# Normalisation work moved from the vector to the scalar engine in the second and third norm phases, with a separate semaphore for the constants and a later wait for the parameters

A Trainium2 kernel in raw Bass, reviewed for correctness before it was run.

## The reference

~~~python
import numpy as np
import jax
import jax.numpy as jnp
def _softmax(x, axis=-1):
    return jax.nn.softmax(x, axis=axis)
def _gelu(x):
    return jax.nn.gelu(x, approximate=True)
def _silu(x):
    return jax.nn.silu(x)
def _sigmoid(x):
    return jax.nn.sigmoid(x)
def _layernorm(x, axis=-1, eps=1e-05):
    m = jnp.mean(x, axis=axis, keepdims=True)
    v = jnp.var(x, axis=axis, keepdims=True)
    return (x - m) / jnp.sqrt(v + eps)
def _scatter_add(tgt, idx, src, axis=0):
    return tgt.at[idx].add(src)
def _segment_sum(src, seg, n):
    return jax.ops.segment_sum(src, seg, n)
kernel_name = 'mk_seq_preln_d1_jaxref_r8_15c86d'
def setup_inputs(seed: int=0):
    np.random.seed(seed)
    _w = jnp.asarray
    def _L0_attn_setup():
        import jax, jax.numpy as jnp
        import numpy as np
        DIM = 128
        DIM_INNER = 192
        BATCH = 4
        SEQ = 512
        def log_g(x):
            return jnp.where(x >= 0, jnp.log(jax.nn.relu(x) + 0.5), -jax.nn.softplus(-x))
        def associative_scan_log(log_coeffs, log_values):
            a_star = jnp.cumsum(log_coeffs, axis=1)
            log_h0_plus_b = jax.lax.cumlogsumexp(log_values - a_star, axis=1)
            return a_star + log_h0_plus_b
        def _reference_tuple_inner(x, W_hg, b_hg, W_out, b_out, h0):
            seq_len = x.shape[1]
            hg = jnp.einsum('bsd,ed->bse', x, W_hg) + b_hg
            hidden, gate = jnp.split(hg, 2, axis=-1)
            log_coeffs = -jax.nn.softplus(gate)
            log_z = -jax.nn.softplus(-gate)
            log_values = log_z + log_g(hidden)
            prev_log_hidden = jnp.broadcast_to(log_g(h0)[None, None, :], (x.shape[0], 1, h0.shape[0]))
            log_values = jnp.concatenate([prev_log_hidden, log_values], axis=1)
            log_coeffs = jnp.pad(log_coeffs, ((0, 0), (1, 0), (0, 0)))
            log_out = associative_scan_log(log_coeffs, log_values)
            out = jnp.exp(log_out[:, -seq_len:])
            next_hidden = out[:, -1:]
            next_log_hidden = log_out[:, -1:]
            y = jnp.einsum('bsd,ed->bse', out, W_out) + b_out
            return (y, next_hidden, next_log_hidden)
        key = jax.random.key(seed)
        ks = jax.random.split(key, 6)
        s_in = 1.0 / np.sqrt(DIM)
        s_out = 1.0 / np.sqrt(DIM_INNER)
        return {'x': jax.random.normal(ks[0], (BATCH, SEQ, DIM), jnp.float32), 'W_hg': jax.random.normal(ks[1], (2 * DIM_INNER, DIM), jnp.float32) * s_in, 'b_hg': jnp.zeros((2 * DIM_INNER,), jnp.float32), 'W_out': jax.random.normal(ks[2], (DIM, DIM_INNER), jnp.float32) * s_out, 'b_out': jnp.zeros((DIM,), jnp.float32), 'h0': jax.random.normal(ks[3], (DIM_INNER,), jnp.float32)}
    _L0_attn_in = _L0_attn_setup()
    def _L0_ffn_setup():
        import jax, jax.numpy as jnp
        import numpy as np
        B, S, D, H, E, F, K = (2, 128, 128, 16, 8, 512, 2)
        EPS = 1e-05
        def _layernorm(x, g, b):
            mu = jnp.mean(x, axis=-1, keepdims=True)
            var = jnp.mean(jnp.square(x - mu), axis=-1, keepdims=True)
            return (x - mu) * jax.lax.rsqrt(var + EPS) * g + b
        key = jax.random.key(seed)
        ks = jax.random.split(key, 12)
        w = lambda k, shape: jax.random.normal(k, shape, dtype=jnp.float32) * 0.02
        return {'x': jax.random.normal(ks[0], (B, S, D), dtype=jnp.float32), 'ln1_g': jnp.ones((D,), jnp.float32), 'ln1_b': jnp.zeros((D,), jnp.float32), 'ln2_g': jnp.ones((D,), jnp.float32), 'ln2_b': jnp.zeros((D,), jnp.float32), 'Wq': w(ks[1], (D, D)), 'Wk': w(ks[2], (D, D)), 'Wv': w(ks[3], (D, D)), 'Wo': w(ks[4], (D, D)), 'Wg': w(ks[5], (D, E)), 'W1': w(ks[6], (E, D, F)), 'b1': jnp.zeros((E, F), jnp.float32), 'W2': w(ks[7], (E, F, D)), 'b2': jnp.zeros((E, D), jnp.float32)}
    _L0_ffn_in = _L0_ffn_setup()
    _d = {'L0_attn_x': _L0_attn_in['x'], 'L0_attn_W_hg': _L0_attn_in['W_hg'], 'L0_attn_b_hg': _L0_attn_in['b_hg'], 'L0_attn_W_out': _L0_attn_in['W_out'], 'L0_attn_b_out': _L0_attn_in['b_out'], 'L0_attn_h0': _L0_attn_in['h0'], 'L0_ffn_ln1_g': _L0_ffn_in['ln1_g'], 'L0_ffn_ln1_b': _L0_ffn_in['ln1_b'], 'L0_ffn_ln2_g': _L0_ffn_in['ln2_g'], 'L0_ffn_ln2_b': _L0_ffn_in['ln2_b'], 'L0_ffn_Wq': _L0_ffn_in['Wq'], 'L0_ffn_Wk': _L0_ffn_in['Wk'], 'L0_ffn_Wv': _L0_ffn_in['Wv'], 'L0_ffn_Wo': _L0_ffn_in['Wo'], 'L0_ffn_Wg': _L0_ffn_in['Wg'], 'L0_ffn_W1': _L0_ffn_in['W1'], 'L0_ffn_b1': _L0_ffn_in['b1'], 'L0_ffn_W2': _L0_ffn_in['W2'], 'L0_ffn_b2': _L0_ffn_in['b2']}
    _x0 = _d['L0_attn_x']
    _d['L0_attn_x'] = jax.random.normal(jax.random.fold_in(jax.random.key(seed), 1), (32, 256, 128), dtype=_x0.dtype)
    del _x0
    return _d
def reference(L0_attn_x, L0_attn_W_hg, L0_attn_b_hg, L0_attn_W_out, L0_attn_b_out, L0_attn_h0, L0_ffn_ln1_g, L0_ffn_ln1_b, L0_ffn_ln2_g, L0_ffn_ln2_b, L0_ffn_Wq, L0_ffn_Wk, L0_ffn_Wv, L0_ffn_Wo, L0_ffn_Wg, L0_ffn_W1, L0_ffn_b1, L0_ffn_W2, L0_ffn_b2):
    def _L0_attn_ref(x, W_hg, b_hg, W_out, b_out, h0):
        import jax, jax.numpy as jnp
        import numpy as np
        DIM = 128
        DIM_INNER = 192
        BATCH = 4
        SEQ = 512
        def log_g(x):
            return jnp.where(x >= 0, jnp.log(jax.nn.relu(x) + 0.5), -jax.nn.softplus(-x))
        def associative_scan_log(log_coeffs, log_values):
            a_star = jnp.cumsum(log_coeffs, axis=1)
            log_h0_plus_b = jax.lax.cumlogsumexp(log_values - a_star, axis=1)
            return a_star + log_h0_plus_b
        def _reference_tuple_inner(x, W_hg, b_hg, W_out, b_out, h0):
            seq_len = x.shape[1]
            hg = jnp.einsum('bsd,ed->bse', x, W_hg) + b_hg
            hidden, gate = jnp.split(hg, 2, axis=-1)
            log_coeffs = -jax.nn.softplus(gate)
            log_z = -jax.nn.softplus(-gate)
            log_values = log_z + log_g(hidden)
            prev_log_hidden = jnp.broadcast_to(log_g(h0)[None, None, :], (x.shape[0], 1, h0.shape[0]))
            log_values = jnp.concatenate([prev_log_hidden, log_values], axis=1)
            log_coeffs = jnp.pad(log_coeffs, ((0, 0), (1, 0), (0, 0)))
            log_out = associative_scan_log(log_coeffs, log_values)
            out = jnp.exp(log_out[:, -seq_len:])
            next_hidden = out[:, -1:]
            next_log_hidden = log_out[:, -1:]
            y = jnp.einsum('bsd,ed->bse', out, W_out) + b_out
            return (y, next_hidden, next_log_hidden)
        return _reference_tuple_inner(x, W_hg, b_hg, W_out, b_out, h0)[0]
    def _L0_ffn_ref(x, ln1_g, ln1_b, ln2_g, ln2_b, Wq, Wk, Wv, Wo, Wg, W1, b1, W2, b2):
        import jax, jax.numpy as jnp
        import numpy as np
        B, S, D, H, E, F, K = (2, 128, 128, 16, 8, 512, 2)
        EPS = 1e-05
        def _layernorm(x, g, b):
            mu = jnp.mean(x, axis=-1, keepdims=True)
            var = jnp.mean(jnp.square(x - mu), axis=-1, keepdims=True)
            return (x - mu) * jax.lax.rsqrt(var + EPS) * g + b
        Bb, Ss, Dd = x.shape
        Dh = Dd // H
        h = _layernorm(x, ln1_g, ln1_b)
        q = (h @ Wq).reshape(Bb, Ss, H, Dh)
        k = (h @ Wk).reshape(Bb, Ss, H, Dh)
        v = (h @ Wv).reshape(Bb, Ss, H, Dh)
        scores = jnp.einsum('bqhd,bkhd->bhqk', q, k) / jnp.sqrt(jnp.float32(Dh))
        attn = jax.nn.softmax(scores, axis=-1)
        ctx = jnp.einsum('bhqk,bkhd->bqhd', attn, v).reshape(Bb, Ss, Dd)
        x = x + ctx @ Wo
        m = _layernorm(x, ln2_g, ln2_b)
        xt = m.reshape(-1, Dd)
        T = xt.shape[0]
        probs = jax.nn.softmax(xt @ Wg, axis=-1)
        wts, idx = jax.lax.top_k(probs, K)
        wts = wts / jnp.sum(wts, axis=-1, keepdims=True)
        h1 = jax.nn.gelu(jnp.einsum('td,edf->etf', xt, W1) + b1[:, None, :])
        ye = jnp.einsum('etf,efd->etd', h1, W2) + b2[:, None, :]
        sel = ye[idx, jnp.arange(T)[:, None], :]
        moe_out = jnp.sum(wts[..., None] * sel, axis=1).reshape(Bb, Ss, Dd)
        return x + moe_out
    x = L0_attn_x
    x = x + _L0_attn_ref(_layernorm(x, axis=-1), L0_attn_W_hg, L0_attn_b_hg, L0_attn_W_out, L0_attn_b_out, L0_attn_h0)
    x = x + _L0_ffn_ref(_layernorm(x, axis=-1), L0_ffn_ln1_g, L0_ffn_ln1_b, L0_ffn_ln2_g, L0_ffn_ln2_b, L0_ffn_Wq, L0_ffn_Wk, L0_ffn_Wv, L0_ffn_Wo, L0_ffn_Wg, L0_ffn_W1, L0_ffn_b1, L0_ffn_W2, L0_ffn_b2)
    return x
_drawn_inputs = setup_inputs
def setup_inputs(seed=0):
    import zlib
    import numpy as np
    out = dict(_drawn_inputs(seed))
    spreads = {'L0_attn_b_hg': (0.0, 0.1),
     'L0_attn_b_out': (0.0, 0.1),
     'L0_ffn_ln1_g': (1.0, 0.6),
     'L0_ffn_ln1_b': (0.0, 0.8),
     'L0_ffn_ln2_g': (1.0, 0.6),
     'L0_ffn_ln2_b': (0.0, 0.8),
     'L0_ffn_b1': (0.0, 0.8),
     'L0_ffn_b2': (0.0, 0.28)}
    factors = {'L0_attn_h0': 3.165,
     'L0_ffn_Wq': 8.0,
     'L0_ffn_Wk': 8.0,
     'L0_ffn_Wv': 3.4,
     'L0_ffn_Wo': 3.972,
     'L0_ffn_W1': 3.478,
     'L0_ffn_W2': 3.185}
    for name, (base, spread) in spreads.items():
        noise = np.random.default_rng([zlib.crc32(name.encode()), seed]).standard_normal(out[name].shape)
        drawn = base * np.exp(spread * noise) if base else spread * noise
        out[name] = jnp.asarray(drawn.astype(out[name].dtype))
    for name, factor in factors.items():
        out[name] = (out[name] * factor).astype(out[name].dtype)
    return out
~~~

## The kernel before

This version passed the check below.

Parts that the change does not touch are left out, as marked.

~~~python
from contextlib import ExitStack
import numpy as np
import concourse.bass as bass
from concourse import mybir
ALU = mybir.AluOpType
ACT = mybir.ActivationFunctionType
AX = mybir.AxisListType
F32 = mybir.dt.float32
F16 = mybir.dt.float16
I32 = mybir.dt.int32
U32 = mybir.dt.uint32
P = 128
D = 128
NB, SL = 32, 256
T = NB * SL
NT = T // P
NG = NT // 4
DI = 192
HC = DI // 2
H, DH = 16, 8
NE, F = 8, 512
FC = F // P
BS = 256
HB, HN, HG = NB // 2, NT // 2, NG // 2
HBLK = -(-(T // BS + NE - 1) // 4) * 4
NBLK = 2 * HBLK
EPS = 1e-5
MUL = 32.0
BIG = 3.0e38
C_ID = 0
C_MASK = C_ID + P
C_TRI = C_MASK + 5
C_KEY = C_TRI + P
C_END = C_KEY + NE
# ... lines 35 to 56 left out
def layer_kernel(nc, x, w_hg, b_hg, w_out, b_out, h0, g1, be1, g2, be2, wq, wk, wv, wo, wg, w1, b1,
                 w2, b2, const, const_sel, const_blk, out):
    x_tok = x.rearrange("b (m p) d -> p (b m) d", p=P)
    out_tok = out.rearrange("b (m p) d -> p (b m) d", p=P)
    xs = nc.dram_tensor("expert_in", (NBLK * BS, D), F32, kind="Internal").ap()
    ys = nc.dram_tensor("expert_out", (NBLK * BS, D), F32, kind="Internal").ap()
    ctx = ExitStack()
    with ctx:
        def sb(name, shape, dt=F32):
            return ctx.enter_context(nc.sbuf_tensor(name, shape, dt))
        def sem(name):
            return ctx.enter_context(nc.semaphore(name))
        bank = [ctx.enter_context(nc.psum_tensor(f"bank{k}", [P, 512], F32)) for k in range(8)]
        cst = sb("cst", [P, C_END])
        ident = cst[:, C_ID:C_ID + P]
        mask = [cst[:, C_MASK + j:C_MASK + j + 1] for j in range(5)]
        sel = sb("sel", [P, 5, 4, P], F16)
        blkn = sb("blkn", [1, NBLK])
        ones = sb("ones", [P, P])
        X = sb("X", [P, NT, D])
        HT = sb("HT", [P, T])
        MH = HT[:, :].rearrange("p (n d) -> p n d", d=D)
        Z = sb("Z", [P, NT, D])
        zflat = Z[:, :, :].rearrange("p n d -> p (n d)")
        mom = sb("mom", [P, 4, 6])
        ssum, sdif, sm2, sq = (sb(n, [P, 4]) for n in ("ssum", "sdif", "sm2", "sq"))
        mean, var, vare, rstd, var2, r12 = ([sb(f"{n}{s}", [P, 4]) for s in range(2)] for n in
                                            ("mean", "var", "vare", "rstd", "var2", "r12"))
        epsc = sb("epsc", [P, 4])
        mhalf = sb("mhalf", [P, 4])
        xh = [sb(f"xh{s}", [P, 4, D]) for s in range(2)]
        whg = sb("whg", [P, 4, HC])
        bhg = sb("bhg", [HC, 4])
        nbg = sb("nbg", [HC, 2])
        wout = sb("wout", [HC + 1, 2, D])
        h0s = sb("h0s", [HC, 2])
        h0g = sb("h0g", [HC, 2])
        h0t = sb("h0t", [HC, 2])
        aff = sb("aff", [P, 4])
        wqk = sb("wqk", [P, 2, D])
        wvo = sb("wvo", [P, 2, D])
# ... lines 98 to 102 left out
        KM = [sb(f"KM{s}", [P, 4, 4, SL], F16) for s in range(2)]
        VA = [sb(f"VA{s}", [P, 2, H, 32]) for s in range(2)]
# ... lines 105 to 124 left out
        KA = view(1024, F16).rearrange("p (g t) -> p g t", g=4)
        QA = [v.rearrange("p (g t) -> p g t", g=4) for v in (view(1024, F16), flat4(xh[0]).bitcast(F16))]
        QM = [view(1024, F16).rearrange("p (g t) -> p g t", g=4) for _ in range(2)]
        nmax = view(2 * H).rearrange("p (t h) -> p t h", t=2)
        nmt = [view(SL, F16) for _ in range(2)]
        PT = [view(512) for _ in range(4)]
        CT = view(1024).rearrange("p (g t) -> p g t", g=4)
        rden = view(2 * H).rearrange("p (t h) -> p t h", t=2)
        CN = view(2 * D).rearrange("p (t d) -> p t d", t=2)
        CNT = view(SL)
        at[0] = 0
        MT = [view(512) for _ in range(2)]
        at[0] = 1024
        lg, key, oh1, oh2, l2, ohs, cum, dst, prd = (view(HN * NE) for _ in range(9))
        m1, m2, r1, r2, w_1, w_2, dif, d1f, d2f = (view(HN) for _ in range(9))
        tot, off, nblk, endb, cnti = (view(NE) for _ in range(5))
# ... lines 141 to 147 left out
        XB = [view(2 * D).rearrange("p (h d) -> p h d", h=2) for _ in range(4)]
        xm = view(BS)
        xmh = [view(BS, F16) for _ in range(2)]
        xml = [view(BS, F16) for _ in range(2)]
        G32 = [view(FC * BS) for _ in range(2)]
        GH = [view(FC * BS, F16) for _ in range(2)]
        GL = [view(FC * BS, F16) for _ in range(2)]
        YB = [view(2 * D).rearrange("p (h d) -> p h d", h=2) for _ in range(2)]
        at[0] = 0
        gat = [view(2 * D).rearrange("p (k d) -> p k d", k=2) for _ in range(8)]
        gat1 = Z[:, :, :].rearrange("p (n k) d -> p n k d", k=2)
        ob = [view(4 * D).rearrange("p (n d) -> p n d", n=4) for _ in range(2)]
        cmb = view(D)
        params_in = sem("params_in")
        bias_ready = sem("bias_ready")
        x_in = [sem(f"x_in{k}") for k in range(2)]
        dve_own = sem("dve_own")
        pool_own = sem("pool_own")
        zero_ready = sem("zero_ready")
        rows_clear = sem("rows_clear")
        ones_ready = sem("ones_ready")
        row_ones = sem("row_ones")
        preset = sem("preset")
        norm1 = sem("norm1")
        rs1 = sem("rs1")
        xh1 = sem("xh1")
        tp1 = sem("tp1")
        xt_ready = sem("xt_ready")
        hg_done = sem("hg_done")
        act_gates = sem("act_gates")
        relu_done = sem("relu_done")
        g_ready = sem("g_ready")
        v_ready = sem("v_ready")
        scan_done = sem("scan_done")
        y_done = sem("y_done")
        x1_ready = sem("x1_ready")
        norm3 = sem("norm3")
        rs3 = sem("rs3")
        xh3 = sem("xh3")
        z_ready = sem("z_ready")
        tp3 = sem("tp3")
        ht_ready = sem("ht_ready")
        htb_ready = sem("htb_ready")
        qk_done = sem("qk_done")
        v_done = sem("v_done")
        hi_ready = sem("hi_ready")
        lo_ready = sem("lo_ready")
        va_ready = sem("va_ready")
        selk_done = sem("selk_done")
        ka_ready = sem("ka_ready")
        km_ready = sem("km_ready")
        selq_done = sem("selq_done")
# ... lines 200 to 240 left out
        gl_ready = sem("gl_ready")
        down_done = sem("down_done")
        yb_ready = sem("yb_ready")
        yb_out = [sem(f"yb_out{k}") for k in range(2)]
        gat_in = [sem(f"gat_in{k}") for k in range(8)]
        gat1_in = sem("gat1_in")
        comb = sem("comb")
        o_out = [sem(f"o_out{k}") for k in range(2)]
        den_ready = sem("den_ready")
        xm_own = sem("xm_own")
        gh_own = sem("gh_own")
        cmb_own = sem("cmb_own")
        NPAR = 19
        def flat(ap):
            return ap.rearrange("p a d -> p (a d)")
        def tile(buf, n):
            return flat(buf[:, bass.ds(n, 1), :])
        def tiles(buf, i):
            return buf[:, bass.ds(4 * i, 4), :]
        def cols(buf, i, n):
            return buf[:, bass.ds(i * n, n)]
        def used(eng, sem_, n):
            if not isinstance(n, int) or n >= 1:
                eng.wait_ge(sem_, n)
        def two_by_two(eng, n, body, lo=0):
            for i in range(2 * (lo == 0)):
                body(i, i)
            with eng.Fori(max(lo // 2, 1), n // 2) as r:
                for s in range(2):
                    body(2 * r + s, s)
# ... lines 271 to 285 left out
        def skewed(eng, n, first, second, lo=0):
# ... lines 287 to 296 left out
            second(n - 1, 1)
        def blocks(eng, first, body, second_half=None):
            for b in range(first, 4):
                body(b, b % 4)
# ... lines 301 to 307 left out
            for b in range(NBLK - 8, NBLK):
                body(b, b % 4)
        def exists(b):
            return not isinstance(b, int) or 0 <= b < NBLK
        block = ctx.enter_context(nc.Block())
        @block.sync
        def _(sp):
            def par(dst, src):
                sp.dma_start(dst, src).then_inc(params_in, 16)
            def load_x(i, s):
                sp.dma_start(tiles(X, i), x_tok[:, bass.ds(4 * i, 4), :]).then_inc(x_in[s], 16)
            load_x(0, 0)
            load_x(1, 1)
            par(cst[:, :], const)
            par(sel[:, :, :, :].rearrange("p a g c -> p (a g c)"), const_sel)
            par(blkn[:, :], const_blk)
            par(whg[:, :, :], w_hg.rearrange("d (k c) -> d k c", c=HC))
            par(bhg[:, :], b_hg)
            par(wout[0:HC, :, :], w_out.rearrange("(u c) d -> c u d", c=HC))
            par(wout[HC:HC + 1, 1, :], b_out)
            par(h0s[:, :], h0)
            par(aff[:, 0:1], g1)
            par(aff[:, 1:2], be1)
            par(aff[:, 2:3], g2)
            par(aff[:, 3:4], be2)
            par(wqk[:, 0, :], wq)
            par(wqk[:, 1, :], wk)
            par(wvo[:, 0, :], wv)
            par(wvo[:, 1, :], wo)
            par(wgs[:, :], wg)
            par(b1s[:, :], b1)
            par(b2s[:, :, :], b2.rearrange("(a e) d -> a e d", a=1).broadcast_to([P, NE, D]))
            with sp.Fori(1, NG // 2) as r:
                for s in range(2):
                    sp.wait_ge(x_in[s], 16 * r)
                    load_x(2 * r + s, s)
            sp.wait_ge(zero_ready, 1)
            rows = NBLK * BS // P
            xz = xs.rearrange("(p r) d -> p (r d)", r=rows)
            for k in range(rows * D // 512):
                sp.dma_start(xz[:, 512 * k:512 * k + 512], zero).then_inc(rows_clear, 16)
            for k in range(2 * NE):
                if k >= 2:
                    sp.wait_ge(wsplit, 2 * (k - 1))
                e = k % NE
                if k < NE:
                    sp.dma_start(wst[k % 2][:, :], w1[e]).then_inc(wst_in[k % 2], 16)
                else:
                    sp.dma_start(wst[k % 2][:, :].rearrange("p (c f) -> p c f", c=FC),
                                 w2[e].rearrange("(c f) d -> f c d", f=P)).then_inc(wst_in[k % 2], 16)
            def store_block(b, s):
                sp.wait_ge(yb_ready, b + 1)
                sp.dma_start(ys[bass.ds(b * BS, BS), :].rearrange("(h p) d -> p h d", p=P), YB[s])\
                  .then_inc(yb_out[s], 16)
            blocks(sp, 0, lambda b, q: store_block(b, q % 2))
            for i in range(NG):
                sp.wait_ge(comb, 4 * i + 4)
                sp.dma_start(out_tok[:, 4 * i:4 * i + 4, :], ob[i % 2]).then_inc(o_out[i % 2], 16)
            for s in range(2):
                sp.wait_ge(o_out[s], 16 * NG // 2)
        @block.gpsimd
        def _(pool):
# ... lines 370 to 378 left out
            pool.wait_ge(preset, 4)
            def rsqrt(i, s, ready, done):
                pool.wait_ge(ready, i + 1)
                nc.gpsimd.tensor_tensor(rstd[s][:, :], vare[s][:, :], mhalf[:, :], ALU.pow).then_inc(done, 1)
            two_by_two(pool, NG, lambda i, s: rsqrt(i, s, norm1, rs1))
            def values_step(i, s):
                for u in range(2):
                    pool.wait_ge(g_ready, 2 * i + u + 1)
                    nc.gpsimd.tensor_tensor(zg[s][:, u, :], zg[s][:, u, :], hv[s][:, u, :], ALU.mult)\
                        .then_inc(v_ready, 1)
            two_by_two(pool, NG, values_step)
            def rsqrt_twice(i, s):
                rsqrt(i, s, norm3, pool_own)
                k = 5 * i + 2
                pool.wait_ge(pool_own, k + 1)
                nc.gpsimd.tensor_tensor(var2[s][:, :], var[s][:, :], rstd[s][:, :], ALU.mult).then_inc(pool_own, 1)
                pool.wait_ge(pool_own, k + 2)
                nc.gpsimd.tensor_tensor(var2[s][:, :], var2[s][:, :], rstd[s][:, :], ALU.mult).then_inc(pool_own, 1)
                pool.wait_ge(pool_own, k + 3)
                nc.gpsimd.tensor_tensor(var2[s][:, :], var2[s][:, :], epsc[:, :], ALU.add).then_inc(pool_own, 1)
                pool.wait_ge(pool_own, k + 4)
                nc.gpsimd.tensor_tensor(r12[s][:, :], var2[s][:, :], mhalf[:, :], ALU.pow).then_inc(pool_own, 1)
                pool.wait_ge(pool_own, k + 5)
                nc.gpsimd.tensor_tensor(r12[s][:, :], r12[s][:, :], rstd[s][:, :], ALU.mult).then_inc(rs3, 1)
            two_by_two(pool, NG, rsqrt_twice)
            def slice_step(b, s):
# ... lines 405 to 423 left out
            def norm5_step(i, s):
                rsqrt(i, s, norm5, rs5)
                nc.gpsimd.tensor_tensor(tiles(X, i), tiles(X, i), tiles(Z, i), ALU.add).then_inc(base_ready, 1)
            def scatter(n):
                for k in range(2):
                    pool.indirect_dma_start(xs, bass.IndirectOffsetOnAxis(idx[:, k, n:n + 1], 0),
                                            MH[:, n, :], None).then_inc(scattered[n // HN], 16)
            two_by_two(pool, HG, norm5_step)
            pool.wait_ge(lg_done, HG)
            next_slice(HB, 0)
            next_slice(HB + 1, 1)
            pool.wait_ge(mh_ready, HG)
            pool.wait_ge(idx_ready, 1)
            for n in range(HN):
# ... lines 438 to 441 left out
            two_by_two(pool, NG, norm5_step, lo=HG)
            pool.wait_ge(mh_ready, NG)
            pool.wait_ge(idx_ready, 2)
            for n in range(HN, NT):
                scatter(n)
            pool.wait_ge(base_ready, NG)
            for half in range(2):
                for s in range(2):
                    pool.wait_ge(yb_out[s], 8 * HBLK * (half + 1))
                for n in range(half * HN, half * HN + HN):
                    if n >= HN + 8:
                        pool.wait_ge(comb, n - 7)
                    for k in range(2):
                        to, done = (gat[n % 8], gat_in[n % 8]) if half else (gat1[:, n], gat1_in)
                        pool.indirect_dma_start(to[:, k, :], None, ys[0:HBLK * BS * (half + 1), :],
                                                bass.IndirectOffsetOnAxis(idx[:, k, n:n + 1], 0))\
                            .then_inc(done, 16)
        @block.scalar
        def _(act):
            def copy(dst, src):
                return nc.scalar.activation(dst, src, ACT.Copy)
            def evac1(i, s):
                act.wait_ge(tp1, i + 1)
                copy(cols(HT, i, 512), bank[6 + s][:, :]).then_inc(xt_ready, 1)
            two_by_two(act, NG, evac1)
            act.wait_ge(bias_ready, 1)
            nc.scalar.activation(h0g[:, :], h0s[:, :], ACT.Sigmoid).then_inc(act_gates, 1)
            def gates(i, s):
                used(act, scan_done, 4 * (i - 1))
                for u in range(2):
                    act.wait_ge(hg_done, 2 * i + u + 1)
                    H_, G_ = bank[2 * u][0:HC, :], bank[2 * u + 1][0:HC, :]
                    nc.scalar.activation(zg[s][:, u, :], G_, ACT.Sigmoid, bias=bhg[:, 2 + u:3 + u])
                    nc.scalar.activation(ag[s][:, u, :], G_, ACT.Sigmoid, bias=nbg[:, u:u + 1], scale=-1.0)
                    nc.scalar.activation(sh[s][:, u, :], H_, ACT.Sigmoid, bias=bhg[:, u:u + 1])\
                        .then_inc(act_gates, 1)
            gates(0, 0)
            peeled(act, NG, gates)
            gates(NG - 1, 1)
            def evac3(i, s):
                act.wait_ge(tp3, i + 1)
                nc.scalar.activation(cols(HT, i, 512), bank[6 + s][:, :], ACT.Identity,
                                     bias=aff[:, 1:2], scale=aff[:, 0:1]).then_inc(ht_ready, 1)
            two_by_two(act, NG, evac3)
            def front_hi(n, s):
                act.wait_ge(qk_done, n + 1)
                copy(hi[s], bank[7][:, :]).then_inc(hi_ready, 1)
            def front_ka(n):
                used(act, km_ready, n)
                for half in range(2):
                    act.wait_ge(selk_done, 2 * n + half + 1)
                    nc.scalar.activation(flat(KA[:, 2 * half:2 * half + 2, :]), bank[6 + half][:, :],
                                         ACT.Identity, bias=mask[4]).then_inc(ka_ready, 1)
            def front_qa(n, s):
                for half in range(2):
                    act.wait_ge(selq_done, 2 * n + half + 1)
                    copy(flat(QA[s][:, 2 * half:2 * half + 2, :]), bank[6 + half][:, :]).then_inc(qa_ready, 1)
            def front_qm(n, s, half):
                act.wait_ge(selm_done, 2 * n + half + 1)
                copy(flat(QM[s][:, 2 * half:2 * half + 2, :]), bank[7 - half][:, :]).then_inc(qm_ready, 1)
            def exp_step(b, c):
                act.wait_ge(st_done, 16 * b + c + 1)
                used(act, pv_done, 16 * b + c - 3)
                nc.scalar.activation(PT[c % 4], bank[2 + c % 2][:, :], ACT.Exp, scale=DH ** -0.5)\
                    .then_inc(exp_done, 1)
            def ctx_evac(b, pair):
                act.wait_ge(pv_done, 16 * b + 8 * pair + 8)
                used(act, ctt_done, 2 * b)
                copy(flat(CT[:, 2 * pair:2 * pair + 2, :]), bank[4 + pair][:, :]).then_inc(ct_ready, 1)
            def attention(b, s, front=True, nxt=True, tail=True):
                for c in range(16):
# ... lines 513 to 516 left out
                        front_qm(b, s, 1)
                    if front and c == 6:
                        front_hi(b + 2, s)
                    if front and c == 8:
                        front_ka(b + 2)
                    if front and c == 9:
                        front_qa(b + 2, s)
                    if c == 10:
                        ctx_evac(b, 0)
                    if nxt and c == 12:
                        front_qm(b + 1, 1 - s, 0)
            def evac5(i, s):
                act.wait_ge(tp5, i + 1)
                used(act, lg_done, i - 1)
                nc.scalar.activation(MT[s], bank[6 + s][:, :], ACT.Identity,
                                     bias=aff[:, 3:4], scale=aff[:, 2:3]).then_inc(mt_ready, 1)
            for half in range(2):
                first = half * HB
                if half:
                    act.wait_ge(route_done, 1)
                for s in range(2):
                    front_hi(first + s, s)
                    front_ka(first + s)
                    front_qa(first + s, s)
                    if s == 0:
# ... lines 542 to 552 left out
            def x_hi(b, q):
                s = q % 2
                act.wait_ge(tp7, b + 1)
                if exists(b + 4):
                    load_block(b + 4, q)
                used(act, up_done, b - 1)
                nc.scalar.activation(xmh[s], bank[s][:, 0:BS], ACT.Identity,
                                     bias=aff[:, 3:4], scale=aff[:, 2:3]).then_inc(xmh_ready, 1)
            def gelu(b, s):
                e = act.value_load(blke[0:1, bass.ds(b, 1)], min_val=0, max_val=NE - 1)
                act.wait_ge(up_done, b + 1)
                used(act, gl_ready, b - 1)
                for c in range(FC):
                    last = nc.scalar.activation(G32[s][:, BS * c:BS * c + BS],
                                                bank[2 + 2 * s + c // 2][:, BS * (c % 2):BS * (c % 2) + BS],
                                                ACT.Gelu_apprx_tanh, bias=b1s[:, bass.ds(e * FC + c, 1)])
                last.then_inc(gelu_done, 1)
            def experts(b, q):
                if exists(b + 3):
                    x_hi(b + 3, (q + 3) % 4)
                if exists(b + 2):
                    gelu(b + 2, q % 2)
            act.wait_ge(scattered[0], 32 * HN)
            for q in range(4):
                load_block(q, q)
            blocks(act, -3, experts, second_half=lambda: act.wait_ge(scattered[1], 32 * HN))
        @block.vector
        def _(dve):
            V = nc.vector
            count = [0]
            for s in range(2):
                V.memset(ot[s][HC:HC + 1, :, :], 1.0).then_inc(row_ones, 1)
            dve.wait_ge(params_in, 16 * NPAR)
            V.tensor_scalar(nbg[:, :], bhg[:, 2:4], -1.0, None, ALU.mult)
            V.tensor_scalar(h0t[:, :], h0s[:, :], 0.0, None, ALU.max).then_inc(bias_ready, 1)
            for s in range(2):
                V.memset(KM[s][:, :, :, :].rearrange("p g j t -> p (g j t)").bitcast(F32), 0.0)
            def moments(i, s, buf, base, done):
                k = base + 3 * i
                for t in range(4):
                    last = V.bn_stats(mom[:, t, :], tile(buf, 4 * i + t))
                last.then_inc(dve_own, 1)
                dve.wait_ge(dve_own, k + 1)
                V.tensor_tensor(ssum[:, :], mom[:, :, 1], mom[:, :, 4], ALU.add)
                V.tensor_tensor(sdif[:, :], mom[:, :, 1], mom[:, :, 4], ALU.subtract)
                V.tensor_tensor(sm2[:, :], mom[:, :, 2], mom[:, :, 5], ALU.add).then_inc(dve_own, 1)
                dve.wait_ge(dve_own, k + 2)
                V.tensor_scalar(mean[s][:, :], ssum[:, :], 0.5, None, ALU.mult)
                V.scalar_tensor_tensor(sq[:, :], sdif[:, :], 0.25, sdif[:, :], ALU.mult, ALU.mult)
                V.tensor_scalar(sm2[:, :], sm2[:, :], 1.0 / D, None, ALU.mult).then_inc(dve_own, 1)
                dve.wait_ge(dve_own, k + 3)
                V.tensor_tensor(var[s][:, :], sm2[:, :], sq[:, :], ALU.add)
                V.scalar_tensor_tensor(vare[s][:, :], sm2[:, :], EPS, sq[:, :], ALU.add, ALU.add).then_inc(done, 1)
            def normed(i, s, buf, rs, done, dst=None, src=None):
                for t in range(4):
                    last = V.tensor_scalar(xh[s][:, t, :] if dst is None else tile(dst, 4 * i + t),
                                           tile(buf, 4 * i + t), mean[s][:, t:t + 1],
                                           (src or rstd)[s][:, t:t + 1], ALU.subtract, ALU.mult)
                if done is not None:
                    last.then_inc(done, 1)
            def moments1(i, s):
                dve.wait_ge(x_in[s], 8 * (i - s) + 16)
                moments(i, s, X, 0, norm1)
            def normed1(i, s):
                dve.wait_ge(rs1, i + 1)
                used(dve, tp1, i - 1)
                normed(i, s, X, rs1, xh1)
            skewed(dve, NG, moments1, normed1)
            own1 = 3 * NG
            dve.wait_ge(act_gates, 1)
            V.scalar_tensor_tensor(h0g[:, :], h0g[:, :], 0.5, h0t[:, :], ALU.min, ALU.add).then_inc(dve_own, 1)
            dve.wait_ge(dve_own, own1 + 1)
            def gates(i, s):
                for u in range(2):
                    dve.wait_ge(act_gates, 2 * i + u + 2)
                    V.tensor_scalar(hv[s][:, u, :], bank[2 * u][0:HC, :], bhg[:, u:u + 1], 0.0,
                                    ALU.add, ALU.max).then_inc(relu_done, 1)
                    dve.wait_ge(relu_done, 2 * i + u + 1)
                    V.scalar_tensor_tensor(hv[s][:, u, :], sh[s][:, u, :], 0.5, hv[s][:, u, :],
                                           ALU.min, ALU.add).then_inc(g_ready, 1)
            def scans(i, s):
                for u in range(2):
                    dve.wait_ge(v_ready, 2 * i + u + 1)
                    for b in range(2):
                        t = slice(SL * b, SL * b + SL)
                        V.tensor_tensor_scan(ot[s][0:HC, u, t], ag[s][:, u, t], zg[s][:, u, t],
                                             h0g[:, u:u + 1], ALU.mult, ALU.add).then_inc(scan_done, 1)
            def add_y(i, s):
                dve.wait_ge(y_done, i + 1)
                V.tensor_tensor(tiles(X, i), bank[4 + s][:, :].rearrange("p (n d) -> p n d", d=D),
                                tiles(X, i), ALU.add).then_inc(x1_ready, 1)
            def recurrence(i, s):
                gates(i, s)
                add_y(i - 1, 1 - s)
                scans(i, s)
            gates(0, 0)
            scans(0, 0)
            peeled(dve, NG, recurrence)
            recurrence(NG - 1, 1)
            add_y(NG - 1, 1)
            def moments3(i, s):
                dve.wait_ge(x1_ready, i + 1)
                moments(i, s, X, own1 + 1, norm3)
            def normed3(i, s):
                dve.wait_ge(rs3, i + 1)
                used(dve, tp3, i - 1)
                normed(i, s, X, rs3, xh3, src=r12)
                normed(i, s, X, rs3, z_ready, dst=Z)
            skewed(dve, NG, moments3, normed3)
            own3 = own1 + 1 + 3 * NG
            def front_lo(n, s):
                dve.wait_ge(hi_ready, n + 1)
                V.scalar_tensor_tensor(lo[s], hi[s], -1.0, bank[7][:, :], ALU.mult, ALU.add)\
                    .then_inc(lo_ready, 1)
            def front_v(n, s):
                dve.wait_ge(v_done, n + 1)
                used(dve, pv_done, 16 * (n - 1))
                V.tensor_copy(VA[s][:, :, :, 0:DH],
                              bank[6][:, 0:2 * D].rearrange("p (k h d) -> p k h d", k=2, d=DH))\
                    .then_inc(va_ready, 1)
            def front_mask(n, s):
                dve.wait_ge(ka_ready, 2 * n + 2)
                used(dve, st_done, 16 * (n - 1))
                for j in range(4):
                    last = V.tensor_scalar(KM[s][:, :, j, :], KA, mask[j], None, ALU.mult)
                last.then_inc(km_ready, 1)
            def max_chunk(n, c):
                g, qt, jp = c // 4, c // 2 % 2, c % 2
                dve.wait_ge(s_done, 16 * n + c + 1)
                V.tensor_reduce(nmax[:, qt, 4 * g + 2 * jp:4 * g + 2 * jp + 2],
                                bank[c % 2][:, :].rearrange("p (j t) -> p j t", j=2),
                                AX.X, ALU.max, negate=True).then_inc(max_done, 1)
                if c in (11, 15):
                    half, k = c // 15, H // 2 * (1 + c // 15)
                    dve.wait_ge(nmt_done, 2 * n + half + 1)
                    V.tensor_scalar(nmt[half][0:k, :], bank[6][0:k, 0:SL], 1.0 / MUL, None, ALU.mult)\
                        .then_inc(nmt_ready, 1)
            def tail_norm(m):
# ... lines 691 to 721 left out
                    if nxt and c == 4:
                        front_v(n, 1 - s)
                    if front and c == 6:
                        front_lo(b + 2, s)
            dve.wait_ge(preset, 4)
            dve.wait_ge(ht_ready, NG)
            def moments5(i, s):
                dve.wait_ge(x3_ready, 2 * i + 2)
                moments(i, s, Z, base5, norm5)
            def normed5(i, s):
                dve.wait_ge(rs5, i + 1)
                used(dve, tp5, i - 1)
                normed(i, s, Z, rs5, xh5)
                normed(i, s, Z, rs5, mh_ready, dst=MH)
            k = [own3]
            def step(ins):
                ins.then_inc(dve_own, 1)
                k[0] += 1
                dve.wait_ge(dve_own, k[0])
            def by_tile(v):
                return v.rearrange("p (n e) -> p n e", e=NE)
            def by_expert(v):
                return v.rearrange("p (e n) -> p e n", e=NE)
            def over_e(v):
                return v[:, :, None].broadcast_to([P, HN, NE])
            keys = cst[:, None, C_KEY:C_KEY + NE].broadcast_to([P, HN, NE])
            def route(half):
                dve.wait_ge(lg_done, HG * (half + 1))
                dve.wait_ge(ones_ready, 1)
                step(V.tensor_copy(lg, bank[0][:, HN * NE * half:HN * NE * (half + 1)]))
                for src, oh, m, r in ((lg, oh1, m1, r1), (l2, oh2, m2, r2)):
                    step(V.tensor_reduce(m, by_tile(src), AX.X, ALU.max))
                    step(V.tensor_tensor(by_tile(key), by_tile(src), over_e(m), ALU.is_equal))
                    step(V.tensor_tensor(by_tile(key), by_tile(key), keys, ALU.mult))
                    step(V.tensor_reduce(r, by_tile(key), AX.X, ALU.max))
                    step(V.tensor_tensor(by_tile(oh), by_tile(key), over_e(r), ALU.is_equal))
                    if src is lg:
                        step(V.scalar_tensor_tensor(l2, oh1, -BIG, lg, ALU.mult, ALU.add))
                V.tensor_tensor(dif, m2, m1, ALU.subtract).then_inc(dif_ready, 1)
                step(V.tensor_tensor(by_expert(ohs).rearrange("p e n -> p n e"), by_tile(oh1), by_tile(oh2), ALU.add))
# ... lines 762 to 781 left out
                step(V.tensor_reduce(blkf[:, :], blkc, AX.X, ALU.add))
                V.tensor_scalar(blke[:, of_half], blkf[:, :], float(NE - 1), None, ALU.min).then_inc(tab_ready, 1)
                tiles_ = slice(HN * half, HN * (half + 1))
                dve.wait_ge(exp6, half + 1)
                step(V.tensor_scalar(w_1, w_2, 1.0, None, ALU.add))
                step(V.reciprocal(wts[:, 0, tiles_], w_1))
                V.tensor_tensor(wts[:, 1, tiles_], w_2, wts[:, 0, tiles_], ALU.mult).then_inc(route_done, 1)
                for done in (idx_ready, tab_ready, route_done):
                    dve.wait_ge(done, half + 1)
# ... lines 791 to 838 left out
            for n in range(NT):
                i = n // 4
                src = gat1[:, n] if n < HN else gat[n % 8]
                if n >= HN:
                    dve.wait_ge(gat_in[n % 8], 32 * ((n - HN) // 8 + 1))
                used(dve, comb, n)
                V.scalar_tensor_tensor(cmb, src[:, 0, :], wts[:, 0, n:n + 1], X[:, n, :],
                                       ALU.mult, ALU.add).then_inc(cmb_own, 1)
                if n % 4 == 0 and i >= 2:
                    dve.wait_ge(o_out[i % 2], 16 * (i // 2))
                dve.wait_ge(cmb_own, n + 1)
                V.scalar_tensor_tensor(ob[i % 2][:, n % 4, :], src[:, 1, :], wts[:, 1, n:n + 1], cmb,
                                       ALU.mult, ALU.add).then_inc(comb, 1)
        @block.tensor
        def _(pe):
            def mm(dst, lhsT, rhs, start=True, stop=True):
                return nc.tensor.matmul(dst, lhsT, rhs, start=start, stop=stop)
            def transposes(bk, src, done):
                for t in range(4):
                    last = nc.tensor.transpose(bk[:, P * t:P * t + P], src[:, t, :], ident)
                last.then_inc(done, 1)
            pe.wait_ge(params_in, 16 * NPAR)
            def tp1_step(i, s):
                pe.wait_ge(xh1, i + 1)
                used(pe, xt_ready, i - 1)
                transposes(bank[6 + s], xh[s], tp1)
            two_by_two(pe, NG, tp1_step)
            pe.wait_ge(row_ones, 2)
            def hidden_gate(i, s):
                pe.wait_ge(xt_ready, i + 1)
                for u in range(2):
                    used(pe, act_gates, 2 * i + u)
                    used(pe, relu_done, 2 * i + u - 1)
                    mm(bank[2 * u][0:HC, :], whg[:, u, :], cols(HT, i, 512))
                    mm(bank[2 * u + 1][0:HC, :], whg[:, 2 + u, :], cols(HT, i, 512)).then_inc(hg_done, 1)
            def y_step(i, s):
                pe.wait_ge(scan_done, 4 * i + 4)
                used(pe, x1_ready, i - 1)
                for t in range(4):
                    for u in range(2):
# ... lines 879 to 883 left out
            def tp3_step(i, s):
                pe.wait_ge(xh3, i + 1)
                used(pe, ht_ready, i - 1)
                transposes(bank[6 + s], xh[s], tp3)
            two_by_two(pe, NG, tp3_step)
            def banks_free(n):
# ... lines 890 to 926 left out
            def s_chunk(n, s, c):
# ... lines 928 to 933 left out
                mm(bank[c % 2][:, :], QA[s][:, g, P * qt:P * qt + P],
                   KM[s][:, g, 2 * jp:2 * jp + 2, :]).then_inc(s_done, 1)
            def max_rows(n, half, front):
                pe.wait_ge(max_done, 16 * n + 8 * half + 8)
# ... lines 938 to 1032 left out
            def tp5_step(i, s):
                pe.wait_ge(xh5, i + 1)
                used(pe, mt_ready, i - 1)
                transposes(bank[6 + s], xh[s], tp5)
# ... lines 1037 to 1041 left out
            for half in range(2):
# ... lines 1043 to 1067 left out
                mm(bank[1][:, 0:NE], ones[:, 0:P], tot)
                mm(bank[2][:, 0:NE], cst[:, C_TRI:C_TRI + P], tot).then_inc(cnt_sum, 1)
            pe.wait_ge(tab_ready, 2)
            pe.wait_ge(wsplit, 4 * NE)
# ... lines 1072 to 1111 left out
def kernel(**inputs):
# ... lines 1113 to 1142 left out
    args = [nc.dram_tensor(k, v.shape, mybir.dt.from_np(v.dtype), kind="ExternalInput").ap()
            for k, v in arrays.items()]
    args.append(nc.dram_tensor("out", (NB, SL, D), F32, kind="ExternalOutput").ap())
# ... lines 1146 to 1148 left out
~~~

## The change

The change shortens the vector engine's critical path. The outer-norm result `Z` is now produced on the scalar engine as `X * rstd + nmr` with `nmr = -mean * rstd`, and the token copy `MH` becomes a scalar-engine copy of `xh` instead of a second normalisation pass. The constants get their own semaphore `const_in`, so the first norm and its transposes start before the other parameters have landed. A clear of `KM`, whose every element is written later, is dropped.

~~~diff
--- before.py
+++ after.py
@@ -81,8 +81,9 @@
         mom = sb("mom", [P, 4, 6])
         ssum, sdif, sm2, sq = (sb(n, [P, 4]) for n in ("ssum", "sdif", "sm2", "sq"))
         mean, var, vare, rstd, var2, r12 = ([sb(f"{n}{s}", [P, 4]) for s in range(2)] for n in
                                             ("mean", "var", "vare", "rstd", "var2", "r12"))
+        nmr = [sb(f"nmr{s}", [P, 4]) for s in range(2)]
         epsc = sb("epsc", [P, 4])
         mhalf = sb("mhalf", [P, 4])
         xh = [sb(f"xh{s}", [P, 4, D]) for s in range(2)]
         whg = sb("whg", [P, 4, HC])
@@ -157,8 +158,9 @@
         gat = [view(2 * D).rearrange("p (k d) -> p k d", k=2) for _ in range(8)]
         gat1 = Z[:, :, :].rearrange("p (n k) d -> p n k d", k=2)
         ob = [view(4 * D).rearrange("p (n d) -> p n d", n=4) for _ in range(2)]
         cmb = view(D)
+        const_in = sem("const_in")
         params_in = sem("params_in")
         bias_ready = sem("bias_ready")
         x_in = [sem(f"x_in{k}") for k in range(2)]
         dve_own = sem("dve_own")
@@ -183,8 +185,9 @@
         x1_ready = sem("x1_ready")
         norm3 = sem("norm3")
         rs3 = sem("rs3")
         xh3 = sem("xh3")
+        nmr_ready = sem("nmr_ready")
         z_ready = sem("z_ready")
         tp3 = sem("tp3")
         ht_ready = sem("ht_ready")
         htb_ready = sem("htb_ready")
@@ -249,9 +252,9 @@
         den_ready = sem("den_ready")
         xm_own = sem("xm_own")
         gh_own = sem("gh_own")
         cmb_own = sem("cmb_own")
-        NPAR = 19
+        NPAR = 18
         def flat(ap):
             return ap.rearrange("p a d -> p (a d)")
         def tile(buf, n):
             return flat(buf[:, bass.ds(n, 1), :])
@@ -316,10 +319,10 @@
                 sp.dma_start(dst, src).then_inc(params_in, 16)
             def load_x(i, s):
                 sp.dma_start(tiles(X, i), x_tok[:, bass.ds(4 * i, 4), :]).then_inc(x_in[s], 16)
             load_x(0, 0)
+            sp.dma_start(cst[:, :], const).then_inc(const_in, 16)
             load_x(1, 1)
-            par(cst[:, :], const)
             par(sel[:, :, :, :].rearrange("p a g c -> p (a g c)"), const_sel)
             par(blkn[:, :], const_blk)
             par(whg[:, :, :], w_hg.rearrange("d (k c) -> d k c", c=HC))
             par(bhg[:, :], b_hg)
@@ -387,8 +390,9 @@
                     nc.gpsimd.tensor_tensor(zg[s][:, u, :], zg[s][:, u, :], hv[s][:, u, :], ALU.mult)\
                         .then_inc(v_ready, 1)
             two_by_two(pool, NG, values_step)
             def rsqrt_twice(i, s):
+                used(pool, z_ready, i - 1)
                 rsqrt(i, s, norm3, pool_own)
                 k = 5 * i + 2
                 pool.wait_ge(pool_own, k + 1)
                 nc.gpsimd.tensor_tensor(var2[s][:, :], var[s][:, :], rstd[s][:, :], ALU.mult).then_inc(pool_own, 1)
@@ -478,8 +482,13 @@
             gates(0, 0)
             peeled(act, NG, gates)
             gates(NG - 1, 1)
             def evac3(i, s):
+                act.wait_ge(nmr_ready, i + 1)
+                for t in range(4):
+                    last = nc.scalar.activation(tile(Z, 4 * i + t), tile(X, 4 * i + t), ACT.Identity,
+                                                bias=nmr[s][:, t:t + 1], scale=rstd[s][:, t:t + 1])
+                last.then_inc(z_ready, 1)
                 act.wait_ge(tp3, i + 1)
                 nc.scalar.activation(cols(HT, i, 512), bank[6 + s][:, :], ACT.Identity,
                                      bias=aff[:, 1:2], scale=aff[:, 0:1]).then_inc(ht_ready, 1)
             two_by_two(act, NG, evac3)
@@ -525,8 +534,10 @@
                         ctx_evac(b, 0)
                     if nxt and c == 12:
                         front_qm(b + 1, 1 - s, 0)
             def evac5(i, s):
+                act.wait_ge(xh5, i + 1)
+                copy(tiles(MH, i), xh[s][:, :, :]).then_inc(mh_ready, 1)
                 act.wait_ge(tp5, i + 1)
                 used(act, lg_done, i - 1)
                 nc.scalar.activation(MT[s], bank[6 + s][:, :], ACT.Identity,
                                      bias=aff[:, 3:4], scale=aff[:, 2:3]).then_inc(mt_ready, 1)
@@ -581,13 +592,8 @@
             V = nc.vector
             count = [0]
             for s in range(2):
                 V.memset(ot[s][HC:HC + 1, :, :], 1.0).then_inc(row_ones, 1)
-            dve.wait_ge(params_in, 16 * NPAR)
-            V.tensor_scalar(nbg[:, :], bhg[:, 2:4], -1.0, None, ALU.mult)
-            V.tensor_scalar(h0t[:, :], h0s[:, :], 0.0, None, ALU.max).then_inc(bias_ready, 1)
-            for s in range(2):
-                V.memset(KM[s][:, :, :, :].rearrange("p g j t -> p (g j t)").bitcast(F32), 0.0)
             def moments(i, s, buf, base, done):
                 k = base + 3 * i
                 for t in range(4):
                     last = V.bn_stats(mom[:, t, :], tile(buf, 4 * i + t))
@@ -617,8 +623,12 @@
                 dve.wait_ge(rs1, i + 1)
                 used(dve, tp1, i - 1)
                 normed(i, s, X, rs1, xh1)
             skewed(dve, NG, moments1, normed1)
+            dve.wait_ge(const_in, 16)
+            dve.wait_ge(params_in, 16 * NPAR)
+            V.tensor_scalar(nbg[:, :], bhg[:, 2:4], -1.0, None, ALU.mult)
+            V.tensor_scalar(h0t[:, :], h0s[:, :], 0.0, None, ALU.max).then_inc(bias_ready, 1)
             own1 = 3 * NG
             dve.wait_ge(act_gates, 1)
             V.scalar_tensor_tensor(h0g[:, :], h0g[:, :], 0.5, h0t[:, :], ALU.min, ALU.add).then_inc(dve_own, 1)
             dve.wait_ge(dve_own, own1 + 1)
@@ -655,10 +665,12 @@
                 moments(i, s, X, own1 + 1, norm3)
             def normed3(i, s):
                 dve.wait_ge(rs3, i + 1)
                 used(dve, tp3, i - 1)
+                used(dve, z_ready, i - 1)
+                V.scalar_tensor_tensor(nmr[s][:, :], mean[s][:, :], -1.0, rstd[s][:, :],
+                                       ALU.mult, ALU.mult).then_inc(nmr_ready, 1)
                 normed(i, s, X, rs3, xh3, src=r12)
-                normed(i, s, X, rs3, z_ready, dst=Z)
             skewed(dve, NG, moments3, normed3)
             own3 = own1 + 1 + 3 * NG
             def front_lo(n, s):
                 dve.wait_ge(hi_ready, n + 1)
@@ -730,10 +742,10 @@
                 moments(i, s, Z, base5, norm5)
             def normed5(i, s):
                 dve.wait_ge(rs5, i + 1)
                 used(dve, tp5, i - 1)
+                used(dve, mh_ready, i - 1)
                 normed(i, s, Z, rs5, xh5)
-                normed(i, s, Z, rs5, mh_ready, dst=MH)
             k = [own3]
             def step(ins):
                 ins.then_inc(dve_own, 1)
                 k[0] += 1
@@ -856,14 +868,15 @@
             def transposes(bk, src, done):
                 for t in range(4):
                     last = nc.tensor.transpose(bk[:, P * t:P * t + P], src[:, t, :], ident)
                 last.then_inc(done, 1)
-            pe.wait_ge(params_in, 16 * NPAR)
+            pe.wait_ge(const_in, 16)
             def tp1_step(i, s):
                 pe.wait_ge(xh1, i + 1)
                 used(pe, xt_ready, i - 1)
                 transposes(bank[6 + s], xh[s], tp1)
             two_by_two(pe, NG, tp1_step)
+            pe.wait_ge(params_in, 16 * NPAR)
             pe.wait_ge(row_ones, 2)
             def hidden_gate(i, s):
                 pe.wait_ge(xt_ready, i + 1)
                 for u in range(2):
~~~

## The check

The check is the build for the chip, then a run in the instruction-level simulator with its race detector on. The run must end, and the outputs must be finite and agree with the reference within bounds. The ways it can end:

A. it passes
B. a data race: two accesses to the same memory (SBUF, PSUM or DRAM) that nothing orders, a PSUM bank conflict among them
C. a semaphore race: a wait that different increments can meet, or an increment or clear that is not ordered with a wait and can change what the wait sees
D. deadlock or hang: instructions wait on each other for ever, whether the build finds the cycle, the simulator stops, or the run times out
E. NaN or inf turns up in an output or on the way
F. wrong values: finite, but they differ from the reference by more than the check allows
G. a read of memory that was never written or still holds another tile's data, or an access out of bounds
H. the build refuses the kernel: no space, an operand or instruction that the hardware rules do not allow, or a check of the builder such as low-precision accumulation
I. the chip stops the program with an error

## The review, before the run

**`Z` on the scalar engine (riskiest).**
- `evac3` waits `nmr_ready, i + 1`. That count is raised by the vector instruction writing `nmr[s]`, which follows `dve.wait_ge(rs3, i + 1)`. `rs3` closes the Pool chain that began with the write of `rstd[s]`, so both pointer operands are ready.
- `X` tile `i` was finished before `moments3(i)`, which waits `x1_ready, i + 1`. The scalar read of `X` inherits that order.
- Reuse of `nmr[s]` after two trips: vector waits `used(dve, z_ready, i - 1)`. At i=2 that is `z_ready >= 1`, so the scalar trip 0 has ended.
- Reuse of `rstd[s]`: Pool has the matching `used(pool, z_ready, i - 1)` at the head of `rsqrt_twice`, before the overwrite. `var2` and `r12` gain no scalar reader.
- `z_ready` still rises once per trip, 16 in all, now from a single engine in order.
- Later accesses to `Z`: vector waits `ht_ready, NG` before attention. The scalar engine raises `ht_ready` after that trip's `Z` writes, so all 64 tiles are complete. Pool's `X += Z` follows through `norm5`.
- If earlier scratch sits in `Z` through `zflat`, `nmr_ready` comes after the vector's `y_done`, `v_ready` and scan work, so the old readers are done.

**`MH` copy.**
- `MH` aliases `HT`. The copy waits `xh5, i + 1`, which carries everything the vector engine knew when it wrote `MH` itself, including `x3_ready, 2 * i + 2`. One group is 512 tokens, two sequences.
- `xh[s]` now has two readers, and both are covered: `used(dve, tp5, i - 1)` and `used(dve, mh_ready, i - 1)`.
- `QA[1]` aliases `xh[0]`. Its next writer is the scalar engine itself, after `route_done`. `route` waits `lg_done, HG`, whose chain passes `mt_ready`, raised after the last copy of the half.
- Pool still waits `mh_ready` for `HG` and then `NG` before scattering, and one increment per trip meets both.

**Deadlock.**
- `rsqrt_twice(i)` needs scalar trip i-2, which needs `normed3(i-2)`, which needs `rs3 >= i-1`. The chain as a whole goes back in trip number, from i to i-2.
- `normed5(i)` needs copy i-2. Before that the scalar engine must end trip i-3, which needs `tp5 >= i-2` and `lg_done >= i-4`. There is no cycle.
- In the first phase PE needs only `const_in`, Pool only `preset`, and `evac1` no parameter. `bias_ready` now comes after the first norm, but the scalar engine asks for it only after all of `evac1`.

**Parameter counts.**
- The remaining `par` calls are: sel, blkn, whg, bhg, two for wout, h0s, four for aff, four for wqk/wvo, wgs, b1s, b2s. That is 18, equal to `NPAR = 18`. `const_in` has one DMA and waits for 16.
- PE waits `params_in` before `hidden_gate`. Vector waits both semaphores before `bias_ready`, so the scalar engine inherits `bhg`, `aff` and `mask[4]`. Pool inherits them through `g_ready`.

**Removed `KM` clear.** `front_mask` writes `KM[s][:, :, j, :]` for j = 0..3 over all partitions, four groups and 256 columns. That is the whole `[P, 4, 4, SL]` tile, and it precedes `km_ready`. `KA` is evacuated from all 128 partitions. No unwritten byte is left to read.

**Shapes and operands.** `tile(Z, …)` and `tile(X, …)` are `[P, D]`; bias and scale are `[P, 1]` fp32, as in the existing `aff` calls. `tiles(MH, i)` and `xh[s]` are both `[P, 4, D]` fp32. The Trainium skill's page "ScalarE: Activation LUTs" gives the form as function of scale times input plus bias, with per-partition pointers allowed.

**Numerics.** `X*rstd - mean*rstd` differs from `(X-mean)*rstd` by a few fp32 roundings, since the mean is small beside the spread. `MH` keeps its previous values given the same `Z`. A near tie in the top-2 routing could flip on such a rounding, but that is unlikely.

**Space.** Two `[P, 4]` tiles add 32 bytes of data per partition, and two semaphores are added. The omitted lines hide the exact total.

Least trusted: the `rstd`/`nmr` reuse across Pool, vector and scalar engines. Both guards are present with the right trip offset.

A 0.88, B 0.04, C 0.01, D 0.02, E 0.005, F 0.02, G 0.01, H 0.01, I 0.005

Forecast: A

## The result

The version passed the check.

## An earlier try

An earlier version of this change failed with a data race:

~~~text
RaceCondition: Single-core race (core 0)
WRITE(rstd0) without proper synchronization with prior op READ(rstd0) which is Activation instruction #114, but this WRITE is only synchronized with Activation instructions through #113.
Prior Instruction I-1584 : ACT Activation wait:S[nmr_ready]>=1 out=[dt.float32@Z_set:[[8192, 128], [1, 128]]] in=[dt.float32@X_set:[[8192, 128], [1, 128]], dt.float32@nmr0_set:[[4, 128], [1, 1]], dt.float32@rstd0_set:[[4, 128], [1, 1]], 0] func=ActivationFunctionType.Identity 
Current Instruction I-398 :  PL TensorTensor wait:S[norm3]>=R[Pool_tmp_395] out=[dt.float32@rstd0_set:[[4, 128], [1, 4]]] in=[dt.float32@vare0_set:[[4, 128], [1, 4]], dt.float32@mhalf_set:[[4, 128], [1, 4]]] op=AluOpType.pow  update:S[pool_own]++1
~~~

From that version to this one:

~~~diff
--- before.py
+++ after.py
@@ -385,18 +385,19 @@
                 nc.gpsimd.tensor_tensor(rstd[s][:, :], vare[s][:, :], mhalf[:, :], ALU.pow).then_inc(done, 1)
             two_by_two(pool, NG, lambda i, s: rsqrt(i, s, norm1, rs1))
             def values_step(i, s):
                 for u in range(2):
                     pool.wait_ge(g_ready, 2 * i + u + 1)
                     nc.gpsimd.tensor_tensor(zg[s][:, u, :], zg[s][:, u, :], hv[s][:, u, :], ALU.mult)\
                         .then_inc(v_ready, 1)
             two_by_two(pool, NG, values_step)
             def rsqrt_twice(i, s):
+                used(pool, z_ready, i - 1)
                 rsqrt(i, s, norm3, pool_own)
                 k = 5 * i + 2
                 pool.wait_ge(pool_own, k + 1)
                 nc.gpsimd.tensor_tensor(var2[s][:, :], var[s][:, :], rstd[s][:, :], ALU.mult).then_inc(pool_own, 1)
                 pool.wait_ge(pool_own, k + 2)
                 nc.gpsimd.tensor_tensor(var2[s][:, :], var2[s][:, :], rstd[s][:, :], ALU.mult).then_inc(pool_own, 1)
                 pool.wait_ge(pool_own, k + 3)
                 nc.gpsimd.tensor_tensor(var2[s][:, :], var2[s][:, :], epsc[:, :], ALU.add).then_inc(pool_own, 1)
                 pool.wait_ge(pool_own, k + 4)
~~~

## Which parts matter

Each of these was run through the same check:

- the change without its part at lines 320 to 482 (from `load_x(1, 1)`) of the kernel before: deadlocked ("DeadlockException: Deadlock detected! / simulate(): machine quiescent with 8 timeline(s) still parked — deadlock: /   core 0 I-12371: parked on SemWait { wait: SyncWait { sync_type: semaphore, id: 115, ant_name: Some("tp1"), wait_mode: sem_ge_reg, wait_value: None, wait_reg: Some("DVE_tmp_3915") }, receive_overhead_ns: 11 }")
- the change without its part at lines 529 to 589 (from `act.wait_ge(tp5, i + 1)`) of the kernel before: failed with a data race ("RaceCondition: Single-core race (core 0) / READ(h0t) without proper synchronization with prior op WRITE(h0t) which is DVE instruction #264, but this READ is only synchronized with DVE instructions through #262. / Prior Instruction I-4120 : DVE TensorScalarPtr out=[dt.float32@h0t_set:[[2, 96], [1, 2]]] in=[dt.float32@h0s_set:[[2, 96], [1, 2]], 0] op0=AluOpType.max reverse0=False op1=AluOpType.bypass reverse1=False apply_transpose=False is_tensor_scalar_addr=False is_scalar_tensor_tensor=False is_tensor_tensor_scan=False negate_second_output=False  update:")
- the change without its part at lines 621 to 660 (from `own1 = 3 * NG`) of the kernel before: deadlocked ("DeadlockException: Deadlock detected! / simulate(): machine quiescent with 30 timeline(s) still parked — deadlock: /   core 0 I-1505: parked on SemWait { wait: SyncWait { sync_type: semaphore, id: 102, ant_name: Some("bias_ready"), wait_mode: sem_ge_imm, wait_value: Some(1), wait_reg: None }, receive_overhead_ns: 8 }")

## Why

The simulator run with the race detector on ended without an error, so every overlap it met was ordered. The earlier try and the partial runs show which lines carry that order in three places.

**`rstd` across Pool and scalar engine.** Before the change, `normed(i, s, X, rs3, z_ready, dst=Z)` read `rstd[s]` on the vector engine. Pool's rewrite waits `norm3`, which the vector engine raises in its own order, so that wait covered the reader.

The reader is now `scale=rstd[s][:, t:t + 1]` in `evac3`, and `norm3` does not cover it. The earlier try lacked `used(pool, z_ready, i - 1)` and raced on `rstd0`.

The read in that report is Activation #114. Before it come 16 `evac1` copies, one `h0g` sigmoid and 16 × 2 × 3 gate activations, 113 in all. So #114 is trip 0, tile 0 of `evac3`, which agrees with its `nmr_ready]>=1`. The next write of `rstd0` is trip 2, where the added guard asks `z_ready >= 1`. That count rises only after the fourth tile of trip 0. An offset of `i - 2` would ask for nothing at trip 2 (not run).

**`nmr` reuse and `xh` reuse.** `used(dve, z_ready, i - 1)` orders the `nmr[s]` rewrite behind the scalar reads of two trips before. `used(dve, mh_ready, i - 1)` does the same for `xh[s]` against the new `MH` copy. No run leaves out either guard alone; the pass shows only that no race was met with both in place.

**`const_in`.** In the tensor engine's order, `pe.wait_ge(const_in, 16)` stands before all of `tp1_step`. The run without lines 320 to 482 hung with the vector engine parked on `tp1`. This fits the loss of the only DMA that raises `const_in`: PE never reaches a transpose, `tp1` stays 0, and `used(dve, tp1, i - 1)` in `normed1` is never met. The earlier lines decide that run, so it says nothing of the `evac3` lines in the same part.

**The moved parameter block.** Without lines 621 to 660, nothing raises `bias_ready`. The scalar engine stands after `evac1` at `act.wait_ge(bias_ready, 1)`, the wait in the report. The vector engine comes to `act_gates, 1`, whose first increment is the `h0g` sigmoid behind that wait.

Without lines 529 to 589, the old block at the top stays as well, so `h0t` is written twice and `bias_ready` rises twice. The first increment meets the scalar wait, so the second `h0t` write is not covered by the round trip. The report names exactly that write and the later read. In the passing version a single write runs through `bias_ready`, the sigmoid and `act_gates` back to the vector read.

**Counts and the dropped clear.** The remaining `par` calls number 18, equal to `NPAR = 18`; 19 would leave the wait unmet (not run). `front_mask` writes all of `KM`. A matmul's read of `KM` elements that were never written would have ended the check as G, and this version passed.

**Not settled.** How far `X * rstd + nmr` moves the outputs is not shown; they only stayed within bounds. Nothing shows how much time the change saves.

## On a chip

The new order rests on semaphore waits in the code, but no chip run is shown. The Trainium skill's page "ScalarE: Activation LUTs" says scale and bias are applied as one fused multiply-add with a single rounding. Whether the simulator rounds alike, and whether a near tie in the top-2 routing could flip, nothing shown settles.

## The review in hindsight

The forecast was right. The deciding step was "Reuse of `rstd[s]`: Pool has the matching `used(pool, z_ready, i - 1)`". The review also named the `rstd`/`nmr` reuse across three engines as the place of least trust. The earlier try failed at `rstd0` for lack of that very line.

The parameter count of 18 against `NPAR`, and the remark that the scalar engine asks for `bias_ready` only after `evac1`, agree with the pass.

A real gap remains. The review looked at the moved block for deadlock and for inherited parameters, but not at `h0t` itself. That tile is written and later read on the vector engine, and its order is the round trip through `bias_ready` and `act_gates`. A partial run shows that a second write of `h0t`, with a second `bias_ready` increment, breaks it. In the version under review the write is single and the order holds, so the verdict was not affected.

## What to carry to other kernels

When a read moves to another engine, list every buffer it reads and look at each later writer: a wait that covered the old reader by its engine's program order may say nothing of the new one, as with `rstd` here. When a block that raises a semaphore moves, make sure it stands exactly once. With none the waiter parked for ever, and with two the first increment met the wait and left the second write uncovered. The Trainium skill's page "VectorE: DVE Perf Modes" says that a read after a write on one engine is not safe by program order alone, so look for the wait that closes each such pair.
